# A change to a kernel

A Trainium2 kernel in raw Bass. Each change is traced through the code before it is run; then its result is given, and at the end why.

## The inputs

From the reference program:

~~~python
kernel_name = 'mk_adj_preln_d2_adj_r2_99d889'
~~~

The reference program's inputs, by name, type and shape:

~~~text
x: float32 [8192, 128]
adj: float32 [8192, 8192]
L0_gnn_h: float32 [8192, 128]
L1_gnn_weight: float32 [128, 128]
L1_gnn_bias: float32 [128]
~~~

## The kernel

This version passes the check below.

~~~python
from contextlib import ExitStack
import concourse.bass as bass
import numpy as np
from concourse import mybir
from concourse.alu_op_type import AluOpType as ALU
F32 = mybir.dt.float32
F32R = mybir.dt.float32r
ACT = mybir.ActivationFunctionType
AX = mybir.AxisListType
P = 128
N, F = 8192, 128
CH = 8
BLK = CH * P
NB = N // BLK
HALF = CH // 2
BANK = 512
BANKS = BLK // BANK
PAIR = 2
LOADS = CH // PAIR
SPLITS = 4
ALPHA = 0.1
LN_EPS = 1e-5
MIN_NORM = 1e-15
MAX_NORM = 1.0 - 0.004
ARTANH_MAX = float(np.float32(1.0 - 1e-7))
SERIES_BELOW = 0.25
SERIES = [1.0 / k for k in (13, 11, 9, 7, 5, 3)]
MID_ACT = {"normalise": (15, 16), "square": 17, "h2T": 20, "mx": 24, "ln1": 27, "tanh": 31, "square_v": 41, "ln2": 46}
MID_DVE = {"x1": 5, "stats": (7, 9), "xn": 19, "mx2": 26, "av": 37, "v": 39, "vn": 42, "tan": 53}
MID_PE = {"y": 1, "h2T": 14, "mx": 18}
MID_POOL = {"pre": 0, "rstd": 3, "xn": 5, "artanh1": 6, "mxn": 7, "ab": 8, "vn": 11, "c": 12}
FINAL_ACT = {"s": 7, "tanh1": 17, "ln": 21, "tanh2": 26}
FINAL_DVE = {"sn": 9, "r": 12, "rn": 15, "scale": 28, "out": 31}
FINAL_PE = {"s": 5}
FINAL_POOL = {"sn": 3, "series": 4, "nx": 5, "coef": 6}
SAVE = 2
SAVE_BEFORE, SAVE_SMALL = (0, 3), (3, 4)
def block_of(i, t):
    return (i + 3 * t + 2) % NB
def build(nc, x, adj, h0, wt, bias, out):
    with ExitStack() as ctx:
        def sb(name, shape, dt=F32):
            return ctx.enter_context(nc.sbuf_tensor(name, shape, dt))
        def sem(name):
            return ctx.enter_context(nc.semaphore(name))
        def psum(name, shape):
            return ctx.enter_context(nc.psum_tensor(name, shape, F32))
        x1_dram = nc.dram_tensor("x1_scratch", (NB, P, CH * F), F32, kind="Internal").ap()
        h = sb("h", [P, NB * CH * F])
        tan = sb("tan", [P, NB * CH * F])
        part = sb("part", [P, NB * BLK])
        raw = sb("raw", [P, CH, BLK])
        a_hi = sb("a_hi", [P, SPLITS, BLK], F32R)
        a_lo = sb("a_lo", [P, SPLITS, BLK], F32R)
        hw_hi = sb("hw_hi", [P, 2, HALF * F], F32R)
        hw_lo = sb("hw_lo", [P, 2, HALF * F], F32R)
        tw_hi = sb("tw_hi", [P, 2, HALF * F], F32R)
        tw_lo = sb("tw_lo", [P, 2, HALF * F], F32R)
        accT = sb("accT", [P, BLK])
        xin = sb("xin", [P, CH, F])
        h0in = sb("h0in", [P, CH, F])
        z = sb("z", [P, CH, F])
        v = sb("v", [P, CH, F])
        sq = sb("sq", [P, CH, F])
        ident = sb("ident", [P, P])
        zeros = sb("zeros", [P, P], mybir.dt.bfloat16)
        zmove = sb("zmove", [P, BANK], mybir.dt.bfloat16)
        w_sb = sb("w_sb", [P, F])
        hb = sb("hb", [P, 1, F])
        y2 = sb("y2", [P, 1])
        w_hb = sb("w_hb", [P, 1])
        bstat = sb("bstat", [P, CH, 6])
        mv = sb("mv", [P, CH, 2])
        def small(name):
            return sb(name, [P, CH])
        c_mhalf, c_minus, c_eps = (small(n) for n in ("c_mhalf", "c_minus", "c_eps"))
        rstd, shift, s_x, s_m, s_d, s_v = small("rstd"), small("shift"), small("s_x"), small("s_m"), small("s_d"), small("s_v")
        s_n, s_r = small("s_n"), small("s_r")
        lnp, lnm, tnh = small("lnp"), small("lnm"), small("tnh")
        arg, co_a, co_b, co_c = (small(n) for n in ("arg", "co_a", "co_b", "co_c"))
        xinv, mnorm, minv, vinv, sinv, rnorm, at_ = (small(n) for n in
                                                     ("xinv", "mnorm", "minv", "vinv", "sinv", "rnorm", "at"))
        T = [small(f"tmp{n}") for n in range(4)]
        hacc = psum("hacc", [P, BLK])
        tacc = psum("tacc", [P, BLK])
        pt = psum("pt", [P, CH, F])
        dots = psum("dots", [P, CH])
        const_in = sem("const_in")
        x_in = sem("x_in")
        adj_in = [sem(f"adj_in{q}") for q in range(LOADS)]
        rows_in = sem("rows_in")
        x1_in = sem("x1_in")
        stored = sem("stored")
        hi_ready = sem("hi_ready")
        lo_ready = sem("lo_ready")
        chunk_used = sem("chunk_used")
        whi_ready = sem("whi_ready")
        wlo_ready = sem("wlo_ready")
        h_ready = sem("h_ready")
        hacc_saved = sem("hacc_saved")
        acc_saved = sem("acc_saved")
        y_psum = sem("y_psum")
        pre_ready = sem("pre_ready")
        x1_ready = sem("x1_ready")
        h2_ready = sem("h2_ready")
        h2_squared = sem("h2_squared")
        xn_ready = sem("xn_ready")
        h2t_psum = sem("h2t_psum")
        h2t_ready = sem("h2t_ready")
        mx_psum = sem("mx_psum")
        mx_ready = sem("mx_ready")
        ln1_arg = sem("ln1_arg")
        ln1_ready = sem("ln1_ready")
        mx_sums = sem("mx_sums")
        tanh_arg = sem("tanh_arg")
        tanh_ready = sem("tanh_ready")
        a_ready, av_ready, bhb_ready = sem("a_ready"), sem("av_ready"), sem("bhb_ready")
        v_ready = sem("v_ready")
        v_squared = sem("v_squared")
        v_sum = sem("v_sum")
        ln2_arg = sem("ln2_arg")
        ln2_ready = sem("ln2_ready")
        c_ready = sem("c_ready")
        tan_ready = sem("tan_ready")
        stats_ready = sem("stats_ready")
        rstd_ready = sem("rstd_ready")
        s_psum = sem("s_psum")
        s_ready = sem("s_ready")
        r_squared, scaled = sem("r_squared"), sem("scaled")
        sn_ready, rn_ready = sem("sn_ready"), sem("rn_ready")
        f_arg1, f_tanh1 = sem("f_arg1"), sem("f_tanh1")
        f_arg2, f_ln = sem("f_arg2"), sem("f_ln")
        f_arg3, f_tanh2 = sem("f_arg3"), sem("f_tanh2")
        f_coef = sem("f_coef")
        out_ready = sem("out_ready")
        carried = sem("carried")
        pool_const = sem("pool_const")
        zero_ready = sem("zero_ready")
        b_sum, b_arg, b_tanh, b_coef, b_ready = (sem(f"bias_{n}") for n in ("sum", "arg", "tanh", "coef", "ready"))
        def wait_apart(eng, s, value):
            eng.wait_ge(s, value)
            if not isinstance(value, int):
                eng.sem_inc(carried)
        step_sems = {}
        def steps(eng, name):
            if name not in step_sems:
                step_sems[name] = sem("steps_" + name)
            s, n = step_sems[name], [0]
            eng.sem_clear(s)
            def step(ins):
                n[0] += 1
                ins.then_inc(s, 1)
                eng.wait_ge(s, n[0])
            return step
        def blk(i):
            return bass.ds(i * BLK, BLK)
        def half_blk(j, half):
            return bass.ds(j * BLK + half * (HALF * F), HALF * F)
        def flat(t3):
            return t3[:, :, :].rearrange("p c f -> p (c f)")
        def per_row(s):
            return s[:, :].rearrange("p (c o) -> p c o", o=1).to_broadcast([P, CH, F])
        rows_after_first = (1, NB)
        P2 = NB * NB
        PAIRS0 = P2 + NB
        PAIRS = (NB - 1) // 2
        LAST0 = PAIRS0 + PAIRS * NB
        LAST = NB // 2
        def small_row_block(p, t):
            return nc.s_assert_within(NB - 1 - p + t, 1, NB - 1,
                                      skip_runtime_bounds_check_because="that row has blocks t <= p only")
        def row_before(i, bank):
            return bass.ds((i - 1) * BLK + bank * BANK, BANK)
        def finals_of_pair(p, slot, final):
            if slot <= CH * NB // 2:
                final(2 * p + 1, slot, False)
            else:
                final(2 * p + 2, slot - CH * NB // 2, True)
        block = ctx.enter_context(nc.Block())
        @block.sync
        def _(sp):
            def load_block(i, j, task, waits=True):
                for q in range(LOADS):
                    if waits:
                        wait_apart(sp, lo_ready, (task - 1) * CH + (q + 1) * PAIR)
                    sp.dma_start(raw[:, q * PAIR:(q + 1) * PAIR, :].rearrange("p c n -> p (c n)"),
                                 adj[i, j, q]).then_inc(adj_in[q], 16)
            def load_rows(n):
                sp.dma_start(flat(xin), x[n - 1]).then_inc(rows_in, 16)
                sp.dma_start(flat(h0in), h0[n - 1]).then_inc(rows_in, 16)
            def store_x1(n):
                sp.wait_ge(x1_ready, n)
                sp.dma_start(x1_dram[n - 1], flat(xin)).then_inc(stored, 16)
            def x1_buffer(small):
                return z if small else xin
            def load_x1(row, small):
                sp.dma_start(flat(x1_buffer(small)), x1_dram[row]).then_inc(x1_in, 16)
            def store_out(n, row, small):
                wait_apart(sp, out_ready, n)
                sp.dma_start(out[row], flat(x1_buffer(small))).then_inc(stored, 16)
            def load_x(t):
                b = sp.snap((3 * t + 2) % NB) if not isinstance(t, int) else block_of(0, t)
                sp.dma_start(h[:, blk(b)], x[b]).then_inc(x_in, 16)
            load_x(0)
            load_block(0, block_of(0, 0), 0, waits=False)
            sp.wait_ge(x_in, 16)
            load_x(1)
            sp.dma_start(hb[:, 0, :], bias.to_broadcast([P, F])).then_inc(const_in, 16)
            sp.dma_start(w_sb[:, :], wt).then_inc(const_in, 16)
            with sp.Fori(1, NB - 1) as t:
                wait_apart(sp, x_in, 16 * t + 16)
                load_x(t + 1)
                load_block(0, sp.snap((3 * t + 2) % NB), t)
            load_block(0, block_of(0, NB - 1), NB - 1)
            with sp.Fori(*rows_after_first) as i:
                load_rows(i)
                for t in range(NB):
                    load_block(i, block_of(i, t), i * NB + t)
                    if t == 2:
                        store_x1(i)
                    if t == NB - 2:
                        sp.wait_ge(stored, 16 * i)
            load_rows(NB)
            for t in range(NB):
                load_block(0, t, P2 + t)
                if t == 2:
                    store_x1(NB)
            sp.wait_ge(stored, 16 * NB)
            def pair_rows(p, t):
                if t == 0:
                    wait_apart(sp, stored, 16 * (NB - 1) + 32 * p)
                    load_x1(p, False)
                if t == 1:
                    with sp.If(p >= 1):
                        row = nc.s_assert_within(NB - p, 1, NB - 1, skip_runtime_bounds_check_because="p >= 1")
                        store_out(2 * p, row, True)
                if t == 5:
                    wait_apart(sp, stored, 16 * NB + 32 * p)
                    store_out(2 * p + 1, p, False)
                    load_x1(NB - 1 - p, True)
            with sp.Fori(0, PAIRS) as p:
                for t in range(NB):
                    if t == 0:
                        load_block(NB - 1 - p, NB - 1 - p, PAIRS0 + p * NB + t)
                    elif t < PAIRS:
                        with sp.If(p >= t):
                            load_block(NB - 1 - p, small_row_block(p, t), PAIRS0 + p * NB + t)
                        with sp.Else():
                            load_block(p + 1, t, PAIRS0 + p * NB + t)
                    else:
                        load_block(p + 1, t, PAIRS0 + p * NB + t)
                    pair_rows(p, t)
            for t in range(NB - LAST):
                load_block(LAST, LAST + t, LAST0 + t)
                if t == 0:
                    sp.wait_ge(stored, 16 * (NB - 1) + 32 * PAIRS)
                    load_x1(LAST - 1, False)
                if t == 1:
                    store_out(2 * PAIRS, NB - PAIRS, True)
                if t == 2:
                    sp.wait_ge(stored, 16 * NB + 32 * PAIRS)
                    load_x1(LAST, True)
            store_out(NB - 1, LAST - 1, False)
            store_out(NB, LAST, True)
            sp.wait_ge(stored, 32 * NB)
        @block.scalar
        def _(act):
            def stage(j, half, use_h, use_t):
                last = None
                if use_h:
                    last = act.activation(hw_hi[:, half, :], h[:, half_blk(j, half)], ACT.Copy)
                if use_t:
                    last = act.activation(tw_hi[:, half, :], tan[:, half_blk(j, half)], ACT.Copy)
                last.then_inc(whi_ready, 1)
            def chunk(task, c, first=False):
                if c % PAIR == 0:
                    act.wait_ge(adj_in[c // PAIR], (task + 1) * 16)
                if not first or c >= SPLITS:
                    act.wait_ge(chunk_used, task * CH + c - SPLITS + 1)
                act.activation(a_hi[:, c % SPLITS, :], raw[:, c, :], ACT.Copy).then_inc(hi_ready, 1)
            def save_acc(i):
                act.wait_ge(chunk_used, i * NB * CH)
                act.activation(accT[:, 0:BANK], hacc[:, 0:BANK], ACT.Copy,
                               scale=1.0 - ALPHA).then_inc(hacc_saved, 1)
                act.activation(part[:, row_before(i, 0)], tacc[:, 0:BANK], ACT.Copy).then_inc(acc_saved, 1)
            def normalise(dst, src, n, signal, chunks=range(CH)):
                act.wait_ge(rstd_ready, n)
                last = None
                for c in chunks:
                    last = act.activation(dst[:, c, :], src[:, c, :], ACT.Relu, bias=shift[:, c:c + 1],
                                          scale=rstd[:, c:c + 1])
                if c == CH - 1:
                    last.then_inc(signal, 1)
            def norm_h(t, chunks=range(CH)):
                j = act.snap((3 * t + 2) % NB) if not isinstance(t, int) else block_of(0, t)
                hj = h[:, blk(j)].rearrange("p (c f) -> p c f", c=CH)
                normalise(hj, hj, t + 1, h_ready, chunks)
            def ln_pair(n, arg_sem, done_sem):
                act.wait_ge(arg_sem, n)
                act.activation(lnp[:, :], arg[:, :], ACT.Ln, bias=1.0, scale=1.0)
                act.activation(lnm[:, :], arg[:, :], ACT.Ln, bias=1.0, scale=-1.0).then_inc(done_sem, 1)
            def tanh(n, arg_sem, done_sem):
                act.wait_ge(arg_sem, n)
                act.activation(tnh[:, :], arg[:, :], ACT.Tanh).then_inc(done_sem, 1)
            def mid(n, slot):
                for q, place in enumerate(MID_ACT["normalise"]):
                    if slot == place:
                        normalise(z, xin, NB + n, h2_ready, range(q * HALF, (q + 1) * HALF))
                if slot == MID_ACT["square"]:
                    act.wait_ge(h2_ready, n)
                    act.activation(flat(sq), flat(z), ACT.Square).then_inc(h2_squared, 1)
                if slot == MID_ACT["h2T"]:
                    act.wait_ge(h2t_psum, n)
                    act.activation(accT[:, :], flat(pt), ACT.Copy).then_inc(h2t_ready, 1)
                if slot == MID_ACT["mx"]:
                    act.wait_ge(mx_psum, n)
                    act.activation(flat(sq), flat(pt), ACT.Square).then_inc(mx_ready, 1)
                if slot == MID_ACT["ln1"]:
                    ln_pair(n, ln1_arg, ln1_ready)
                if slot == MID_ACT["tanh"]:
                    tanh(n, tanh_arg, tanh_ready)
                if slot == MID_ACT["square_v"]:
                    act.wait_ge(v_ready, n)
                    act.activation(flat(sq), flat(v), ACT.Square).then_inc(v_squared, 1)
                if slot == MID_ACT["ln2"]:
                    ln_pair(n, ln2_arg, ln2_ready)
            def final(n, slot, small):
                if slot == FINAL_ACT["s"]:
                    act.wait_ge(s_psum, n)
                    act.activation(flat(sq), flat(pt), ACT.Square).then_inc(s_ready, 1)
                if slot == FINAL_ACT["tanh1"]:
                    tanh(n, f_arg1, f_tanh1)
                if slot == FINAL_ACT["ln"]:
                    ln_pair(n, f_arg2, f_ln)
                if slot == FINAL_ACT["tanh2"]:
                    tanh(n, f_arg3, f_tanh2)
            def first_row(t, norm, first=False):
                act.wait_ge(h_ready, t + 1)
                for c in range(CH):
                    if c % HALF == 0:
                        stage(block_of(0, t), c // HALF, True, False)
                    chunk(t, c, first)
                    if norm and c in (4, 5):
                        norm_h(t + 1, range((c - 4) * HALF, (c - 3) * HALF))
            norm_h(0)
            first_row(0, True, True)
            with act.Fori(1, NB - 1) as t:
                first_row(t, True)
            act.wait_ge(b_arg, 1)
            act.activation(tnh[:, 0:1], arg[:, 0:1], ACT.Tanh).then_inc(b_tanh, 1)
            first_row(NB - 1, False)
            with act.Fori(*rows_after_first) as i:
                for t in range(NB):
                    j, task = act.snap(block_of(i, t)), i * NB + t
                    def chunks(use_t):
                        for c in range(CH):
                            if use_t and c == 0:
                                act.wait_ge(tan_ready, i if t == NB - 1 else j + 1)
                            if c % HALF == 0:
                                stage(j, c // HALF, True, use_t)
                            if t == 0 and c == SAVE:
                                save_acc(i)
                            chunk(task, c)
                            mid(i, t * CH + c + 1)
                    if t == NB - 1:
                        chunks(True)
                    else:
                        with act.If(j < i):
                            chunks(True)
                        with act.Else():
                            chunks(False)
            for t in range(NB):
                act.wait_ge(tan_ready, NB if t == NB - 1 else NB - 1)
                for c in range(CH):
                    if c % HALF == 0:
                        stage(t, c // HALF, False, True)
                    if t == 0 and c == SAVE:
                        save_acc(NB)
                    chunk(P2 + t, c)
                    mid(NB, t * CH + c + 1)
            with act.Fori(0, PAIRS) as p:
                for t in range(NB):
                    def chunks(j):
                        for c in range(CH):
                            if c % HALF == 0:
                                stage(j, c // HALF, False, True)
                            chunk(PAIRS0 + p * NB + t, c)
                            finals_of_pair(p, t * CH + c + 1, final)
                    if t == 0:
                        chunks(NB - 1 - p)
                    elif t < PAIRS:
                        with act.If(p >= t):
                            chunks(small_row_block(p, t))
                        with act.Else():
                            chunks(t)
                    else:
                        chunks(t)
            for t in range(NB - LAST):
                for c in range(CH):
                    if c % HALF == 0:
                        stage(LAST + t, c // HALF, False, True)
                    chunk(LAST0 + t, c)
                    final(NB - 1, t * CH + c + 1, False)
            for slot in range(CH * LAST + 1):
                final(NB, slot, True)
        @block.vector
        def _(dve):
            def chunk(task, c):
                dve.wait_ge(hi_ready, task * CH + c + 1)
                dve.tensor_tensor(a_lo[:, c % SPLITS, :], raw[:, c, :],
                                  a_hi[:, c % SPLITS, :].bitcast(F32), ALU.subtract).then_inc(lo_ready, 1)
            def save_acc(i):
                dve.wait_ge(chunk_used, i * NB * CH)
                dve.tensor_scalar(accT[:, BANK:BLK], hacc[:, BANK:BLK], 1.0 - ALPHA, None,
                                  ALU.mult).then_inc(hacc_saved, 1)
                dve.tensor_copy(part[:, row_before(i, 1)], tacc[:, BANK:BLK]).then_inc(acc_saved, 1)
            def save_sum(blocks, row, acc):
                wait_apart(dve, chunk_used, blocks * CH)
                dve.tensor_tensor(accT[:, :], acc[:, :], part[:, blk(row)], ALU.add).then_inc(acc_saved, 1)
            def stats(src, chunks=range(CH)):
                step = steps(dve, "stats")
                last = None
                for c in chunks:
                    last = dve.bn_stats(bstat[:, c, :], src[:, c, :])
                step(last)
                for c in chunks:
                    last = dve.bn_aggr(mv[:, c, :], bstat[:, c, :])
                if c == CH - 1:
                    last.then_inc(stats_ready, 1)
            def row_sums(dst, src):
                return dve.tensor_reduce(dst[:, :], src[:, :, :], AX.X, ALU.add)
            def stats_h(t, chunks=range(CH)):
                wait_apart(dve, x_in, 16 * (t + 1))
                j = dve.snap((3 * t + 2) % NB) if not isinstance(t, int) else block_of(0, t)
                stats(h[:, blk(j)].rearrange("p (c f) -> p c f", c=CH), chunks)
            def mid(n, slot):
                if slot == MID_DVE["x1"]:
                    dve.wait_ge(pre_ready, n)
                    dve.wait_ge(y_psum, n)
                    dve.tensor_tensor(xin[:, :, :], pt[:, :, :], xin[:, :, :], ALU.add).then_inc(x1_ready, 1)
                for q, place in enumerate(MID_DVE["stats"]):
                    if slot == place:
                        wait_apart(dve, x1_ready, n)
                        stats(xin, range(q * HALF, (q + 1) * HALF))
                if slot == MID_DVE["xn"]:
                    dve.wait_ge(h2_squared, n)
                    row_sums(s_x, sq).then_inc(xn_ready, 1)
                if slot == MID_DVE["mx2"]:
                    dve.wait_ge(mx_ready, n)
                    dve.tensor_copy(s_d[:, :], dots[:, :])
                    row_sums(s_m, sq).then_inc(mx_sums, 1)
                if slot == MID_DVE["av"]:
                    dve.wait_ge(a_ready, n)
                    dve.tensor_tensor(v[:, :, :], pt[:, :, :], per_row(co_a), ALU.mult).then_inc(av_ready, 1)
                if slot == MID_DVE["v"]:
                    dve.wait_ge(av_ready, n)
                    dve.wait_ge(bhb_ready, n)
                    dve.tensor_tensor(v[:, :, :], v[:, :, :], sq[:, :, :], ALU.add).then_inc(v_ready, 1)
                if slot == MID_DVE["vn"]:
                    dve.wait_ge(v_squared, n)
                    row_sums(s_v, sq).then_inc(v_sum, 1)
                if slot == MID_DVE["tan"]:
                    dve.wait_ge(c_ready, n)
                    tj = tan[:, blk(n - 1)].rearrange("p (c f) -> p c f", c=CH)
                    dve.tensor_tensor(tj, v[:, :, :], per_row(co_c), ALU.mult).then_inc(tan_ready, 1)
            def final(n, slot, small):
                x1 = z if small else xin
                if slot == FINAL_DVE["sn"]:
                    dve.wait_ge(s_ready, n)
                    row_sums(s_n, sq).then_inc(sn_ready, 1)
                if slot == FINAL_DVE["r"]:
                    dve.scalar_tensor_tensor(h0in[:, :, :], pt[:, :, :], 0.0, sq[:, :, :],
                                             ALU.is_gt, ALU.mult).then_inc(r_squared, 1)
                if slot == FINAL_DVE["rn"]:
                    dve.wait_ge(r_squared, n)
                    row_sums(s_r, h0in).then_inc(rn_ready, 1)
                if slot == FINAL_DVE["scale"]:
                    dve.wait_ge(f_coef, n)
                    dve.scalar_tensor_tensor(v[:, :, :], pt[:, :, :], 0.0, per_row(co_c),
                                             ALU.max, ALU.mult).then_inc(scaled, 1)
                if slot == FINAL_DVE["out"]:
                    dve.wait_ge(scaled, n)
                    dve.wait_ge(x1_in, 16 * n)
                    dve.tensor_tensor(x1[:, :, :], x1[:, :, :], v[:, :, :], ALU.add).then_inc(out_ready, 1)
            def first_row(t, norm):
                for c in range(CH):
                    chunk(t, c)
                    if norm and c < 2:
                        stats_h(t + 1, range(c * HALF, (c + 1) * HALF))
            stats_h(0)
            first_row(0, True)
            step = steps(dve, "bias")
            dve.wait_ge(const_in, 32)
            step(dve.tensor_tensor(sq[:, 0, :], hb[:, 0, :], hb[:, 0, :], ALU.mult))
            dve.tensor_reduce(s_n[:, 0:1], sq[:, 0, :], AX.X, ALU.add).then_inc(b_sum, 1)
            with dve.Fori(1, NB - 1) as t:
                first_row(t, True)
            step = steps(dve, "hb")
            dve.wait_ge(b_coef, 1)
            step(dve.tensor_scalar(hb[:, 0, :], hb[:, 0, :], co_c[:, 0:1], None, ALU.mult))
            step(dve.tensor_tensor(sq[:, 0, :], hb[:, 0, :], hb[:, 0, :], ALU.mult))
            dve.tensor_reduce(y2[:, 0:1], sq[:, 0, :], AX.X, ALU.add)
            step(dve.tensor_tensor(sq[:, 1, :], hb[:, 0, :], w_sb[:, :], ALU.mult))
            dve.tensor_reduce(w_hb[:, 0:1], sq[:, 1, :], AX.X, ALU.add).then_inc(b_ready, 1)
            first_row(NB - 1, False)
            with dve.Fori(*rows_after_first) as i:
                for t in range(NB):
                    for c in range(CH):
                        if t == 0 and c == SAVE:
                            save_acc(i)
                        chunk(i * NB + t, c)
                        mid(i, t * CH + c + 1)
            for t in range(NB):
                for c in range(CH):
                    if t == 0 and c == SAVE:
                        save_acc(NB)
                    chunk(P2 + t, c)
                    mid(NB, t * CH + c + 1)
            with dve.Fori(0, PAIRS) as p:
                for t in range(NB):
                    for c in range(CH):
                        if (t, c) == SAVE_BEFORE:
                            save_sum(PAIRS0 + p * NB, p, tacc)
                        if (t, c) == SAVE_SMALL:
                            save_sum(PAIRS0 + p * (NB + 1) + 1, NB - 1 - p, hacc)
                        chunk(PAIRS0 + p * NB + t, c)
                        finals_of_pair(p, t * CH + c + 1, final)
            for t in range(NB - LAST):
                for c in range(CH):
                    if (t, c) == SAVE_BEFORE:
                        save_sum(LAST0, LAST - 1, tacc)
                    chunk(LAST0 + t, c)
                    final(NB - 1, t * CH + c + 1, False)
            save_sum(LAST0 + NB - LAST, LAST, hacc)
            for slot in range(CH * LAST + 1):
                final(NB, slot, True)
        @block.gpsimd
        def _(pool):
            def stage(j, task, half, use_h, use_t):
                wait_apart(pool, whi_ready, task * 2 + half + 1)
                last = None
                if use_h:
                    last = pool.tensor_tensor(hw_lo[:, half, :], h[:, half_blk(j, half)],
                                              hw_hi[:, half, :].bitcast(F32), ALU.subtract)
                if use_t:
                    last = pool.tensor_tensor(tw_lo[:, half, :], tan[:, half_blk(j, half)],
                                              tw_hi[:, half, :].bitcast(F32), ALU.subtract)
                last.then_inc(wlo_ready, 1)
            def arithmetic(name, w=CH):
                step = steps(pool, name)
                def end(ins, done):
                    if done is None:
                        step(ins)
                    else:
                        ins.then_inc(done, 1)
                def tt(o, a, b, op, done=None):
                    end(pool.tensor_tensor(o[:, 0:w], a[:, 0:w], b[:, 0:w], op), done)
                def ts(o, a, s1, op1, s2=None, op2=None, done=None):
                    if op2 is None:
                        end(pool.tensor_scalar(o[:, 0:w], a[:, 0:w], s1, None, op1), done)
                    else:
                        end(pool.tensor_scalar(o[:, 0:w], a[:, 0:w], s1, s2, op1, op2), done)
                def mul(o, a, b, done=None):
                    tt(o, a, b, ALU.mult, done)
                def power(o, a, exponent, done=None):
                    tt(o, a, exponent, ALU.pow, done)
                def norms(inverse, norm, squares, norm_done=None):
                    ts(inverse, squares, MIN_NORM * MIN_NORM, ALU.max)
                    mnorm_sq = T[3]
                    ts(mnorm_sq, squares, MIN_NORM * MIN_NORM, ALU.max)
                    power(inverse, inverse, c_mhalf)
                    mul(norm, mnorm_sq, inverse, norm_done)
                return tt, ts, mul, power, norms
            series_sum, mask = T[0], T[1]
            def series(ops):
                tt, ts, mul, power, norms = ops
                ts(mask, arg, SERIES_BELOW, ALU.is_lt)
                square = T[2]
                mul(square, arg, arg)
                ts(series_sum, square, SERIES[0], ALU.mult, SERIES[1], ALU.add)
                for k in SERIES[2:]:
                    mul(series_sum, series_sum, square)
                    ts(series_sum, series_sum, k, ALU.add)
                mul(series_sum, series_sum, square)
                ts(series_sum, series_sum, 1.0, ALU.add)
                mul(series_sum, series_sum, arg)
            def artanh(ops, o):
                tt, ts, mul, power, norms = ops
                tt(o, lnp, lnm, ALU.subtract)
                ts(o, o, 0.5, ALU.mult)
                tt(series_sum, series_sum, o, ALU.subtract)
                mul(series_sum, series_sum, mask)
                tt(o, o, series_sum, ALU.add)
            def inverse_std(n):
                tt, ts, mul, power, norms = arithmetic("inverse_std")
                wait_apart(pool, stats_ready, n)
                step = steps(pool, "eps")
                step(pool.tensor_tensor(rstd[:, :], mv[:, :, 1], c_eps[:, :], ALU.add))
                power(rstd, rstd, c_mhalf)
                step(pool.tensor_tensor(shift[:, :], mv[:, :, 0], rstd[:, :], ALU.mult))
                ts(shift, shift, -1.0, ALU.mult, done=rstd_ready)
            def mid(n, at):
                if at == MID_POOL["pre"]:
                    step = steps(pool, "pre")
                    wait_apart(pool, rows_in, 32 * n)
                    step(pool.tensor_scalar(h0in[:, :, :], h0in[:, :, :], ALPHA, 0.0, ALU.mult, ALU.add))
                    pool.tensor_tensor(xin[:, :, :], h0in[:, :, :], xin[:, :, :], ALU.add).then_inc(pre_ready, 1)
                if at == MID_POOL["rstd"]:
                    inverse_std(NB + n)
                if at == MID_POOL["xn"]:
                    tt, ts, mul, power, norms = arithmetic("xn")
                    wait_apart(pool, xn_ready, n)
                    norms(xinv, mnorm, s_x)
                    ts(arg, mnorm, ARTANH_MAX, ALU.min, done=ln1_arg)
                if at == MID_POOL["artanh1"]:
                    ops = arithmetic("artanh1")
                    wait_apart(pool, ln1_ready, n)
                    series(ops)
                    artanh(ops, at_)
                    ops[2](xinv, at_, xinv)
                if at == MID_POOL["mxn"]:
                    tt, ts, mul, power, norms = arithmetic("mxn")
                    wait_apart(pool, mx_sums, n)
                    norms(minv, mnorm, s_m)
                    mul(arg, xinv, mnorm, done=tanh_arg)
                if at == MID_POOL["ab"]:
                    tt, ts, mul, power, norms = arithmetic("ab")
                    norm, r, xy, den = tnh, minv, T[0], T[1]
                    wait_apart(pool, tanh_ready, n)
                    ts(norm, tnh, MAX_NORM, ALU.min)
                    mul(r, norm, minv)
                    mul(norm, norm, norm)
                    step = steps(pool, "den")
                    step(pool.tensor_scalar(den[:, :], norm[:, :], y2[:, 0:1], None, ALU.mult))
                    mul(xy, r, s_d)
                    ts(xy, xy, 2.0, ALU.mult, 1.0, ALU.add)
                    tt(den, den, xy, ALU.add)
                    ts(den, den, MIN_NORM, ALU.max)
                    power(den, den, c_minus)
                    step(pool.tensor_scalar(xy[:, :], xy[:, :], y2[:, 0:1], None, ALU.add))
                    mul(xy, xy, r)
                    mul(co_a, xy, den, done=a_ready)
                    ts(norm, norm, -1.0, ALU.mult, 1.0, ALU.add)
                    mul(co_b, norm, den)
                    pool.tensor_tensor(sq[:, :, :], hb[:, :, :].to_broadcast([P, CH, F]), per_row(co_b),
                                       ALU.mult).then_inc(bhb_ready, 1)
                if at == MID_POOL["vn"]:
                    tt, ts, mul, power, norms = arithmetic("vn")
                    wait_apart(pool, v_sum, n)
                    norms(vinv, mnorm, s_v)
                    ts(arg, mnorm, MAX_NORM, ALU.min, done=ln2_arg)
                if at == MID_POOL["c"]:
                    ops = arithmetic("c")
                    wait_apart(pool, ln2_arg, n)
                    series(ops)
                    wait_apart(pool, ln2_ready, n)
                    artanh(ops, at_)
                    ops[2](co_c, at_, vinv, done=c_ready)
            def final(n, at, small):
                if at == FINAL_POOL["sn"]:
                    tt, ts, mul, power, norms = arithmetic("sn")
                    wait_apart(pool, sn_ready, n)
                    norms(sinv, arg, s_n, norm_done=f_arg1)
                    wait_apart(pool, rn_ready, n)
                    norms(xinv, rnorm, s_r)
                if at == FINAL_POOL["series"]:
                    ops = arithmetic("series")
                    wait_apart(pool, f_tanh1, n)
                    wait_apart(pool, f_arg1, n)
                    ops[1](arg, tnh, MAX_NORM, ALU.min, done=f_arg2)
                    wait_apart(pool, f_arg2, n)
                    series(ops)
                if at == FINAL_POOL["nx"]:
                    ops = arithmetic("nx")
                    tt, ts, mul, power, norms = ops
                    wait_apart(pool, f_ln, n)
                    artanh(ops, at_)
                    mul(co_a, at_, sinv)
                    mul(rnorm, rnorm, co_a)
                    ts(rnorm, rnorm, MIN_NORM, ALU.max)
                    ts(arg, rnorm, 1.0, ALU.mult, done=f_arg3)
                    power(rnorm, rnorm, c_minus)
                    mul(co_a, co_a, rnorm)
                if at == FINAL_POOL["coef"]:
                    tt, ts, mul, power, norms = arithmetic("coef")
                    wait_apart(pool, f_tanh2, n)
                    ts(tnh, tnh, MAX_NORM, ALU.min)
                    mul(co_c, tnh, co_a, done=f_coef)
            step = steps(pool, "const")
            step(pool.memset(c_mhalf[:, :], -0.5))
            step(pool.memset(c_eps[:, :], LN_EPS))
            step(pool.memset(c_minus[:, :], -1.0))
            pool.memset(zeros[:, :], 0.0).then_inc(zero_ready, 1)
            pool.memset(zmove[:, :], 0.0).then_inc(zero_ready, 1)
            inverse_std(1)
            step(pool.memset(ident[:, :], 0.0))
            pool.affine_select(out=ident[:, :], in_=ident[:, :], compare_op=ALU.not_equal, fill=1.0,
                               base=0, pattern=[[-1, P]], channel_multiplier=1).then_inc(pool_const, 1)
            def first_row(t, norm):
                for half in range(2):
                    stage((3 * t + 2) % NB, t, half, True, False)
                    if norm and half == 0:
                        inverse_std(t + 2)
            first_row(0, True)
            with pool.Fori(1, NB - 1) as t:
                first_row(t, True)
            tt, ts, mul, power, norms = arithmetic("bias", 1)
            pool.wait_ge(b_sum, 1)
            norms(xinv, arg, s_n, norm_done=b_arg)
            pool.wait_ge(b_tanh, 1)
            ts(co_a, tnh, MAX_NORM, ALU.min)
            mul(co_c, co_a, xinv, done=b_coef)
            first_row(NB - 1, False)
            pool.wait_ge(b_ready, 1)
            with pool.Fori(*rows_after_first) as i:
                for t in range(NB):
                    j, task = pool.snap(block_of(i, t)), i * NB + t
                    def halves(use_t):
                        for half in range(2):
                            stage(j, task, half, True, use_t)
                            mid(i, 2 * t + half)
                    if t == NB - 1:
                        halves(True)
                    else:
                        with pool.If(j < i):
                            halves(True)
                        with pool.Else():
                            halves(False)
            for t in range(NB):
                for half in range(2):
                    stage(t, P2 + t, half, False, True)
                    mid(NB, 2 * t + half)
            with pool.Fori(0, PAIRS) as p:
                for t in range(NB):
                    def halves(j):
                        for half in range(2):
                            stage(j, PAIRS0 + p * NB + t, half, False, True)
                            at = 2 * t + half
                            if at < NB:
                                final(2 * p + 1, at, False)
                            else:
                                final(2 * p + 2, at - NB, True)
                    if t == 0:
                        halves(NB - 1 - p)
                    elif t < PAIRS:
                        with pool.If(p >= t):
                            halves(small_row_block(p, t))
                        with pool.Else():
                            halves(t)
                    else:
                        halves(t)
            for t in range(NB - LAST):
                for half in range(2):
                    stage(LAST + t, LAST0 + t, half, False, True)
                    final(NB - 1, 2 * t + half, False)
            for at in range(NB):
                final(NB, at, True)
        @block.tensor
        def _(pe):
            def product(acc, w_hi, w_lo, half, c, start):
                slot, w = c % SPLITS, bass.ts(c % HALF, F)
                last = None
                for n, (ws, a) in enumerate(((w_hi, a_hi), (w_lo, a_hi), (w_hi, a_lo))):
                    for b in range(BANKS):
                        last = pe.matmul(acc[:, bass.ts(b, BANK)], ws[:, half, w], a[:, slot, bass.ts(b, BANK)],
                                         start=start and n == 0, stop=False, skip_group_check=True)
                return last
            def chunk(task, c, use_h, use_t, start_h=False, acc=tacc, start=False, row=None):
                if c % HALF == 0:
                    pe.wait_ge(wlo_ready, task * 2 + c // HALF + 1)
                pe.wait_ge(lo_ready, task * CH + c + 1)
                last = None
                if use_h:
                    last = product(hacc, hw_hi, hw_lo, c // HALF, c, start_h and c == 0)
                if row is not None:
                    pe.wait_ge(acc_saved, 2 * row)
                    zero_tacc()
                if use_t:
                    last = product(acc, tw_hi, tw_lo, c // HALF, c, start and c == 0)
                last.then_inc(chunk_used, 1)
            def zero_tacc():
                for b in range(BANKS):
                    pe.matmul(tacc[:, bass.ts(b, BANK)], zeros[:, :], zmove[:, :], start=True, stop=False,
                              skip_group_check=True)
            def transpose(src, signal):
                last = None
                for c in range(CH):
                    last = pe.transpose(pt[:, c, :], src(c), ident[:, :])
                last.then_inc(signal, 1)
            def mid(n, slot):
                if slot == MID_PE["y"]:
                    transpose(lambda c: accT[:, bass.ts(c, P)], y_psum)
                if slot == MID_PE["h2T"]:
                    pe.wait_ge(h2_ready, n)
                    transpose(lambda c: z[:, c, :], h2t_psum)
                if slot == MID_PE["mx"]:
                    pe.wait_ge(h2t_ready, n)
                    last = None
                    for c in range(CH):
                        pe.matmul(pt[:, c, :], accT[:, bass.ts(c, P)], w_sb[:, :], start=True, stop=True)
                        last = pe.matmul(dots[:, c:c + 1], accT[:, bass.ts(c, P)], w_hb[:, :], start=True, stop=True)
                    last.then_inc(mx_psum, 1)
            def final(n, slot, small):
                if slot == FINAL_PE["s"]:
                    transpose(lambda c: accT[:, bass.ts(c, P)], s_psum)
            pe.wait_ge(zero_ready, 2)
            pe.wait_ge(pool_const, 1)
            zero_tacc()
            for c in range(CH):
                chunk(0, c, True, False, start_h=True)
            pe.wait_ge(const_in, 32)
            with pe.Fori(1, NB) as t:
                for c in range(CH):
                    chunk(t, c, True, False)
            with pe.Fori(*rows_after_first) as i:
                pe.wait_ge(hacc_saved, 2 * i)
                for t in range(NB):
                    j, task = pe.snap(block_of(i, t)), i * NB + t
                    def chunks(use_t):
                        for c in range(CH):
                            chunk(task, c, True, use_t, start_h=t == 0, row=i if (t, c) == (0, 0) else None)
                            mid(i, t * CH + c + 1)
                    if t == NB - 1:
                        chunks(True)
                    else:
                        with pe.If(j < i):
                            chunks(True)
                        with pe.Else():
                            chunks(False)
            pe.wait_ge(acc_saved, 2 * NB)
            zero_tacc()
            for t in range(NB):
                for c in range(CH):
                    chunk(P2 + t, c, False, True)
                    mid(NB, t * CH + c + 1)
            with pe.Fori(0, PAIRS) as p:
                for t in range(NB):
                    def chunks(acc):
                        if t == 0:
                            wait_apart(pe, acc_saved, 2 * NB + 2 * p)
                        for c in range(CH):
                            chunk(PAIRS0 + p * NB + t, c, False, True, acc=acc, start=t == 0)
                            finals_of_pair(p, t * CH + c + 1, final)
                        if t == 0:
                            wait_apart(pe, acc_saved, 2 * NB + 2 * p + 1)
                            zero_tacc()
                    if t == 0:
                        chunks(hacc)
                    elif t < PAIRS:
                        with pe.If(p >= t):
                            chunks(hacc)
                        with pe.Else():
                            chunks(tacc)
                    else:
                        chunks(tacc)
            pe.wait_ge(acc_saved, 2 * NB + 2 * PAIRS)
            for t in range(NB - LAST):
                for c in range(CH):
                    chunk(LAST0 + t, c, False, True, acc=hacc, start=t == 0)
                    final(NB - 1, t * CH + c + 1, False)
            pe.wait_ge(acc_saved, 2 * NB + 2 * PAIRS + 2)
            final(NB, FINAL_PE["s"], True)
def kernel(x, adj, L0_gnn_h, L1_gnn_weight, L1_gnn_bias):
    import concourse.bacc as bacc
    from concourse.bass_utils import run_bass_kernel_spmd
    def rows(a):
        return np.ascontiguousarray(a).reshape(NB, P, CH * F)
    blocks = np.asarray(adj).reshape(NB, P, CH, NB, P, LOADS, PAIR).transpose(0, 3, 5, 4, 6, 2, 1)
    arrays = {
        "x": rows(x),
        "adj": np.ascontiguousarray(blocks).reshape(NB, NB, LOADS, P, PAIR * BLK),
        "h0": rows(L0_gnn_h),
        "wt": np.ascontiguousarray(np.asarray(L1_gnn_weight).T),
        "bias": np.ascontiguousarray(L1_gnn_bias).reshape(1, F),
    }
    nc = bacc.Bacc("TRN2", target_bir_lowering=False, num_devices=1)
    args = [nc.dram_tensor(n, a.shape, F32, kind="ExternalInput").ap() for n, a in arrays.items()]
    out = nc.dram_tensor("out", (NB, P, CH * F), F32, kind="ExternalOutput").ap()
    build(nc, *args, out)
    r = run_bass_kernel_spmd(nc, [arrays], core_ids=[0])
    return r.results[0]["out"].reshape(N, F)
~~~

## The check

Each version is built for the chip and then run in the instruction-level simulator with its race detector on. The run must end, and the outputs must be finite and agree with the reference within bounds. A version can fail by a data race, a semaphore race, a deadlock, NaN or inf, wrong values, a read of memory that it has not written, or a refusal by the build. The simulator fills memory that was never written with NaN and refuses most reads of bytes that still belong to an earlier tile.

## Change 1, to the kernel above

~~~diff
--- before.py
+++ after.py
@@ -33,6 +33,7 @@
 FINAL_DVE = {"sn": 9, "r": 12, "rn": 15, "scale": 28, "out": 31}
 FINAL_PE = {"s": 5}
 FINAL_POOL = {"sn": 3, "series": 4, "nx": 5, "coef": 6}
+NORM_H, STATS_H = (2, 3), (4, 5)
 SAVE = 2
 SAVE_BEFORE, SAVE_SMALL = (0, 3), (3, 4)
 def block_of(i, t):
@@ -179,8 +180,8 @@
         block = ctx.enter_context(nc.Block())
         @block.sync
         def _(sp):
-            def load_block(i, j, task, waits=True):
-                for q in range(LOADS):
+            def load_block(i, j, task, waits=True, loads=range(LOADS)):
+                for q in loads:
                     if waits:
                         wait_apart(sp, lo_ready, (task - 1) * CH + (q + 1) * PAIR)
                     sp.dma_start(raw[:, q * PAIR:(q + 1) * PAIR, :].rearrange("p c n -> p (c n)"),
@@ -202,15 +203,19 @@
                 b = sp.snap((3 * t + 2) % NB) if not isinstance(t, int) else block_of(0, t)
                 sp.dma_start(h[:, blk(b)], x[b]).then_inc(x_in, 16)
             load_x(0)
-            load_block(0, block_of(0, 0), 0, waits=False)
+            load_block(0, block_of(0, 0), 0, waits=False, loads=range(1))
             sp.wait_ge(x_in, 16)
             load_x(1)
+            load_block(0, block_of(0, 0), 0, waits=False, loads=range(1, LOADS))
+            sp.wait_ge(x_in, 32)
+            load_x(2)
             sp.dma_start(hb[:, 0, :], bias.to_broadcast([P, F])).then_inc(const_in, 16)
             sp.dma_start(w_sb[:, :], wt).then_inc(const_in, 16)
-            with sp.Fori(1, NB - 1) as t:
-                wait_apart(sp, x_in, 16 * t + 16)
-                load_x(t + 1)
+            with sp.Fori(1, NB - 2) as t:
+                wait_apart(sp, x_in, 16 * t + 32)
+                load_x(t + 2)
                 load_block(0, sp.snap((3 * t + 2) % NB), t)
+            load_block(0, block_of(0, NB - 2), NB - 2)
             load_block(0, block_of(0, NB - 1), NB - 1)
             with sp.Fori(*rows_after_first) as i:
                 load_rows(i)
@@ -340,8 +345,9 @@
                     if c % HALF == 0:
                         stage(block_of(0, t), c // HALF, True, False)
                     chunk(t, c, first)
-                    if norm and c in (4, 5):
-                        norm_h(t + 1, range((c - 4) * HALF, (c - 3) * HALF))
+                    if norm and c in NORM_H:
+                        q = NORM_H.index(c)
+                        norm_h(t + 1, range(q * HALF, (q + 1) * HALF))
             norm_h(0)
             first_row(0, True, True)
             with act.Fori(1, NB - 1) as t:
@@ -485,15 +491,18 @@
             def first_row(t, norm):
                 for c in range(CH):
                     chunk(t, c)
-                    if norm and c < 2:
-                        stats_h(t + 1, range(c * HALF, (c + 1) * HALF))
+                    if norm and c in STATS_H:
+                        q = STATS_H.index(c)
+                        stats_h(t + 2, range(q * HALF, (q + 1) * HALF))
             stats_h(0)
+            dve.wait_ge(rstd_ready, 1)
+            stats_h(1)
             first_row(0, True)
             step = steps(dve, "bias")
             dve.wait_ge(const_in, 32)
             step(dve.tensor_tensor(sq[:, 0, :], hb[:, 0, :], hb[:, 0, :], ALU.mult))
             dve.tensor_reduce(s_n[:, 0:1], sq[:, 0, :], AX.X, ALU.add).then_inc(b_sum, 1)
-            with dve.Fori(1, NB - 1) as t:
+            with dve.Fori(1, NB - 2) as t:
                 first_row(t, True)
             step = steps(dve, "hb")
             dve.wait_ge(b_coef, 1)
@@ -502,6 +511,7 @@
             dve.tensor_reduce(y2[:, 0:1], sq[:, 0, :], AX.X, ALU.add)
             step(dve.tensor_tensor(sq[:, 1, :], hb[:, 0, :], w_sb[:, :], ALU.mult))
             dve.tensor_reduce(w_hb[:, 0:1], sq[:, 1, :], AX.X, ALU.add).then_inc(b_ready, 1)
+            first_row(NB - 2, False)
             first_row(NB - 1, False)
             with dve.Fori(*rows_after_first) as i:
                 for t in range(NB):
@@ -699,10 +709,15 @@
             def first_row(t, norm):
                 for half in range(2):
                     stage((3 * t + 2) % NB, t, half, True, False)
-                    if norm and half == 0:
-                        inverse_std(t + 2)
-            first_row(0, True)
-            with pool.Fori(1, NB - 1) as t:
+                    if norm and half == 1:
+                        wait_apart(pool, h_ready, t + 2)
+                        inverse_std(t + 3)
+            stage(block_of(0, 0), 0, 0, True, False)
+            inverse_std(2)
+            stage(block_of(0, 0), 0, 1, True, False)
+            wait_apart(pool, h_ready, 2)
+            inverse_std(3)
+            with pool.Fori(1, NB - 2) as t:
                 first_row(t, True)
             tt, ts, mul, power, norms = arithmetic("bias", 1)
             pool.wait_ge(b_sum, 1)
@@ -710,6 +725,7 @@
             pool.wait_ge(b_tanh, 1)
             ts(co_a, tnh, MAX_NORM, ALU.min)
             mul(co_c, co_a, xinv, done=b_coef)
+            first_row(NB - 2, False)
             first_row(NB - 1, False)
             pool.wait_ge(b_ready, 1)
             with pool.Fori(*rows_after_first) as i:
~~~

### Trace

1. Hunks in order.
- Constants: `NORM_H, STATS_H = (2, 3), (4, 5)`.
- SP: `load_block` gains `loads`. The start becomes x0, pair 0 of block 0, x1, pairs 1..3, x2. The loop becomes `Fori(1, NB - 2)` with `load_x(t + 2)`, and task 6 is peeled. This touches `raw`, `h`, `x_in` and `adj_in`.
- ACT: `norm_h(t + 1)` moves from c = 4, 5 to c = 2, 3. The surrounding loop is not altered.
- DVE: `stats_h(1)` comes before row 0 behind `rstd_ready`. Then `stats_h(t + 2)` runs at c = 4, 5, the loop ends at NB - 2, and task 6 is peeled after the bias code. This touches `bstat`, `mv` and `stats_ready`.
- Pool: `inverse_std` moves behind half 1 with an `h_ready` wait. Row 0 is spelled out, the loop ends at NB - 2, and `first_row(NB - 2, False)` is placed after the bias arithmetic. This touches `rstd`, `shift`, `wlo_ready` and `b_tanh`.

2. Loads, with NB = 8. `Fori` excludes its end: PE runs task 0 and then `Fori(1, NB)`, for 8 tasks. SP issues x0, waits 16, issues x1, waits 32, issues x2. Trip t=1 waits 48 and loads x3; t=3 waits 80 and loads x5; t=5 waits 112 and loads x7. Only one x load is in flight at a time, so every multiple of 16 is exact, as the Trainium skill's DMA page requires for a shared semaphore. The final value is 128, which matches `stats_h(7)` waiting 16*8.

3. Adjacency loads: task 0 issues `loads=range(1)` and `range(1, LOADS)`, so each of the four `adj_in[q]` gets 16 once. Tasks 1..5 are in the loop, 6 and 7 are peeled. Task 1 at q=0 waits `lo_ready` 2, and DVE's subtract waits for `hi_ready`, so both readers of `raw[:, 0:2]` are done. Nothing is skipped or doubled.

4. Can `mv` be overwritten before Pool reads it? `stats_h(1)` follows `dve.wait_ge(rstd_ready, 1)`, after `inverse_std(1)` read `mv`. `stats_h(2)` at c=4 of task 0 follows `hi_ready` 5. ACT reaches that only after `norm_h(1)` at c=2 waited for `rstd_ready` 2. At t=3, `stats_h(5)` follows `hi_ready` 29, and ACT had waited `rstd_ready` 5 at c=2. At t=5, `stats_h(7)` likewise follows `rstd_ready` 7. The transitive chain through ACT protects it.

5. Can `rstd` and `shift` be overwritten while ACT normalises? `inverse_std(2)` follows the half 0 stage, which waits `whi_ready` 1; ACT's stage follows `act.wait_ge(h_ready, t + 1)`, so `norm_h(0)` has finished. `inverse_std(3)` waits `h_ready` 2; at t=1 the call `inverse_std(4)` waits 3; at t=5 the call `inverse_std(8)` waits 7, after `norm_h(6)`. The added wait closes this.

6. Counts for statistics: DVE yields 2 before row 0, one in row 0 and five in trips 1..5, which is 8. Pool calls `inverse_std` with 1, 2, 3 and then 4..8. ACT normalises blocks 0..7, the last at task 6 with `rstd_ready` 8. All sides agree on 8.

7. Does the opening progress? DVE supplies `stats_ready` 2 without ACT's row 0. Pool waits `whi_ready` 1, which ACT gives at c=0, does `inverse_std(2)`, and ACT's c=2 proceeds. Pool's half 1 needs `whi_ready` 2, given at ACT c=4, which needs `chunk_used` 1. PE has `wlo_ready` 1 from half 0 and `pool_const`. DVE reaches c=5 with `hi_ready` 6, so `inverse_std(3)` runs. Row 0 completes.

8. Middle trip t=3: ACT c=2 needs `rstd_ready` 5, produced by Pool at the end of its trip 2 from DVE's trip 2. Pool half 1 waits `whi_ready` 8 and `h_ready` 5, both given by ACT by c=4. DVE's `stats_h(5)` waits `x_in` 96, loaded in SP's trip 3. No cycle forms.

9. The last rows around the bias come next. Pool's order is now: trips 1..5, `pool.wait_ge(b_sum, 1)`, norms with `norm_done=b_arg`, `pool.wait_ge(b_tanh, 1)`, `done=b_coef`, then `first_row(NB - 2, False)`. So Pool leaves its loop having staged tasks 0..5, with `wlo_ready` = 12, and stops for `b_tanh`.

10. Who increments `b_tanh`? Only `act.activation(tnh[:, 0:1], arg[:, 0:1], ACT.Tanh).then_inc(b_tanh, 1)`, which stands after `with act.Fori(1, NB - 1) as t:`. That loop covers t = 1..6. Can ACT finish t=6 before Pool stages task 6? It waits `h_ready` 7, stages half 0, and does c=0, 1, 2 and 3 with `chunk_used` 45, 46, 47 and 48. The norm halves at c=2, 3 need `rstd_ready` 8, which exists. At c=4 it stages half 1 and `chunk` executes `act.wait_ge(chunk_used, 49)`.

11. `chunk_used` 49 is PE's chunk (6, 0). That chunk starts with `pe.wait_ge(wlo_ready, task * 2 + c // HALF + 1)`, that is 13. The thirteenth increment is Pool's `stage` for task 6, half 0, inside `first_row(NB - 2, False)`, behind `b_tanh`. The cycle is Pool on `b_tanh`, ACT on `chunk_used` 49, PE on `wlo_ready` 13, then Pool again.

12. Does another path open it? `b_tanh` and `wlo_ready` have no other producer for these values. The 4 slots of `a_hi` give exactly the four chunks c=0..3 of slack, and ACT has four more chunks to issue. Previously Pool's loop ran t=1..6 and staged task 6 before the bias code, so ACT could leave its loop. DVE also stands at `dve.wait_ge(b_coef, 1)` before its peeled row 6. That adds another blocked engine: even with Pool staging, PE's `lo_ready` 49 would depend on `b_coef`, which Pool gives after `b_tanh`.

13. Operands and memory are unchanged by the diff. The buffers reused in rows 0..5 are ordered by steps 4 and 5, so no race or bad read precedes the stop. The wait cycle of steps 9 to 12 is met on every schedule, near the end of the first block row. The forecast is a hang, independent of timing.

Verdict before the run: it deadlocks (chance of passing: 2 in 100).

### Result

The version deadlocked.

~~~text
DeadlockException: Deadlock detected!
simulate(): machine quiescent with 24 timeline(s) still parked — deadlock:
  core 0 I-10237: parked on SemWait { wait: SyncWait { sync_type: semaphore, id: 113, ant_name: Some("wlo_ready"), wait_mode: sem_ge_reg, wait_value: None, wait_reg: Some("PE_tmp_6376") }, receive_overhead_ns: 12 }
  core 0 I-1302: parked on SemWait { wait: SyncWait { sync_type: semaphore, id: 111, ant_name: Some("chunk_used"), wait_mode: sem_ge_reg, wait_value: None, wait_reg: Some("Activation_tmp_1299") }, receive_overhead_ns: 8 }
  core 0 I-150: parked on SemWait { wait: SyncWait { sync_type: semaphore, id: 110, ant_name: Some("lo_ready"), wait_mode: sem_ge_imm, wait_value: Some(50), wait_reg: None }, receive_overhead_ns: 0 }
  core 0 I-3458: parked on SemWait { wait: SyncWait { sync_type: semaphore, id: 164, ant_name: Some("bias_coef"), wait_mode: sem_ge_imm, wait_value: Some(1), wait_reg: None }, receive_overhead_ns: 7 }
[cut]
~~~

## Trying a fix

Steps 9 to 12 found this. `I-3458` on `bias_coef` 1 is DVE before its peeled row; `I-150` on `lo_ready` 50 is SP's task 7 load. PE's `wlo_ready` and ACT's `chunk_used` waits are step 11's; Pool's line is likely in the cut. Task 6 must precede the bias waits on Pool and DVE.

~~~diff
--- before.py
+++ after.py
@@ -505,4 +505,5 @@
             with dve.Fori(1, NB - 2) as t:
                 first_row(t, True)
+            first_row(NB - 2, False)
             step = steps(dve, "hb")
             dve.wait_ge(b_coef, 1)
@@ -512,5 +513,4 @@
             step(dve.tensor_tensor(sq[:, 1, :], hb[:, 0, :], w_sb[:, :], ALU.mult))
             dve.tensor_reduce(w_hb[:, 0:1], sq[:, 1, :], AX.X, ALU.add).then_inc(b_ready, 1)
-            first_row(NB - 2, False)
             first_row(NB - 1, False)
             with dve.Fori(*rows_after_first) as i:
@@ -720,4 +720,5 @@
             with pool.Fori(1, NB - 2) as t:
                 first_row(t, True)
+            first_row(NB - 2, False)
             tt, ts, mul, power, norms = arithmetic("bias", 1)
             pool.wait_ge(b_sum, 1)
@@ -726,5 +727,4 @@
             ts(co_a, tnh, MAX_NORM, ALU.min)
             mul(co_c, co_a, xinv, done=b_coef)
-            first_row(NB - 2, False)
             first_row(NB - 1, False)
             pool.wait_ge(b_ready, 1)
~~~

Pool raises `wlo_ready` to 14 and DVE raises `lo_ready` to 56 before either stands at a bias wait. PE can finish task 6, ACT leaves its loop and issues the tanh, and `b_coef` follows. Task 7 still comes after the bias code, as in the passing kernel, and no count changes. The risk left is a race in the shifted statistics that the hang hid; the `rstd_ready` and `h_ready` orderings seem to cover `mv`, `rstd` and `shift`. Chance of passing: 90 in 100.

The patched version passed the check.

The run confirms that task 6 before the bias waits cures the cycle; it was not run on a chip, and neither move was run alone. "Task 6 must precede the bias waits" holds only while the `Tanh` follows ACT's task 6; peeling that row behind the `Tanh` is another order (not run). Pool's place in the cut lines was a guess. The patch keeps the prefetch and moved statistics, giving up only bias code before task 6.

## Why change 1 failed

The deciding rule comes from the code: a wait must not precede, in its own queue, work that its producer needs. Before the change, Pool's and DVE's loops included task 6, as ACT's did, so all three had that task ahead of their waits on `b_tanh`, `b_coef` and `b_arg`. These are real semaphore waits, so a chip would hang too.

The trace in hindsight. The forecast was right. Steps 9 to 11 decided it, and their values recount correctly. Step 12 also found DVE's own stop at `dve.wait_ge(b_coef, 1)`, a second hold on the same task, which the patched version removes as well. Step 7 has one slip that does not touch the verdict: ACT's `stage` at c = 4 stands before the `chunk` that waits for `chunk_used` 1, so `whi_ready` 2 does not need that count. The pass of the patched version, which keeps the prefetch and the moved statistics, fits steps 2 to 6 and 8.

To carry over. When a prefetch shortens one engine's loop and peels its last task, compare on every engine where one-off handshakes stand relative to that task, and check that no engine waits before supplying work that the handshake's producer needs, allowing only for the slots it can run ahead.
